# A change to a kernel

A Trainium2 kernel in Tile for eight cores. Each change is traced through the code before it is run; then its result is given, and at the end why.

## The inputs

From the reference program:

~~~python
kernel_name = 'mk_seq_preln_d1_jaxref_r8_77fbf1'
_drawn_inputs = setup_float32
def setup_float32(seed: int=0):
    np.random.seed(seed)
    _w = jnp.asarray
    def _L0_attn_setup():
        import jax, jax.numpy as jnp
        import numpy as np
        N_HEADS = 16
        key = jax.random.key(0)
        ks = jax.random.split(key, 9)
        B, S, D = (2, 256, 256)
        s = 0.02
        return {'X': jax.random.normal(ks[0], (B, S, D), jnp.float32), 'Wq': jax.random.normal(ks[1], (D, D), jnp.float32) * s, 'bq': jax.random.normal(ks[2], (D,), jnp.float32) * s, 'Wk': jax.random.normal(ks[3], (D, D), jnp.float32) * s, 'bk': jax.random.normal(ks[4], (D,), jnp.float32) * s, 'Wv': jax.random.normal(ks[5], (D, D), jnp.float32) * s, 'bv': jax.random.normal(ks[6], (D,), jnp.float32) * s, 'Wo': jax.random.normal(ks[7], (D, D), jnp.float32) * s, 'bo': jax.random.normal(ks[8], (D,), jnp.float32) * s}
    _L0_attn_in = _L0_attn_setup()
    def _L0_ffn_setup():
        import jax, jax.numpy as jnp
        import numpy as np
        K_TOP = 2
        key = jax.random.key(0)
        k0, k1, k2 = jax.random.split(key, 3)
        B, S, D, E, F = (4, 256, 256, 8, 256)
        x = jax.random.normal(k0, (B, S, D), dtype=jnp.float32)
        Wr = jax.random.normal(k1, (D, E), dtype=jnp.float32) * 0.02
        We = jax.random.normal(k2, (E, D, F), dtype=jnp.float32) * 0.02
        be = jnp.zeros((E, F), dtype=jnp.float32)
        return {'x': x, 'Wr': Wr, 'We': We, 'be': be}
    _L0_ffn_in = _L0_ffn_setup()
    _d = {'L0_attn_X': _L0_attn_in['X'], 'L0_attn_Wq': _L0_attn_in['Wq'], 'L0_attn_bq': _L0_attn_in['bq'], 'L0_attn_Wk': _L0_attn_in['Wk'], 'L0_attn_bk': _L0_attn_in['bk'], 'L0_attn_Wv': _L0_attn_in['Wv'], 'L0_attn_bv': _L0_attn_in['bv'], 'L0_attn_Wo': _L0_attn_in['Wo'], 'L0_attn_bo': _L0_attn_in['bo'], 'L0_ffn_Wr': _L0_ffn_in['Wr'], 'L0_ffn_We': _L0_ffn_in['We'], 'L0_ffn_be': _L0_ffn_in['be']}
    _x0 = _d['L0_attn_X']
    _d['L0_attn_X'] = jax.random.normal(jax.random.fold_in(jax.random.key(0), 1), (1, 2048, 256), dtype=_x0.dtype)
    del _x0
    return _d
def setup_float32(seed=0):
    import zlib
    import numpy as np
    out = dict(_drawn_inputs(seed))
    spreads = {'L0_ffn_be': (0.0, 0.1)}
    factors = {'L0_attn_Wq': 8.0,
     'L0_attn_bq': 8.0,
     'L0_attn_Wk': 8.0,
     'L0_attn_bk': 8.0,
     'L0_attn_Wv': 4.347,
     'L0_attn_bv': 2.722}
    for name, (base, spread) in spreads.items():
        noise = np.random.default_rng([zlib.crc32(name.encode()), seed]).standard_normal(out[name].shape)
        drawn = base * np.exp(spread * noise) if base else spread * noise
        out[name] = jnp.asarray(drawn.astype(out[name].dtype))
    for name, factor in factors.items():
        out[name] = (out[name] * factor).astype(out[name].dtype)
    return out
def setup_inputs():
    return {k: jnp.asarray(v).astype(jnp.bfloat16) for k, v in setup_float32(0).items()}
~~~

## The kernel

This version passes the check below. Parts that the changes do not touch are left out, as marked.

~~~python
import math
from concourse import bass, mybir
from concourse.libnrt import CoreAddress, get_dma_mask_from_physical, logical_to_physical_core_id
F32 = mybir.dt.float32
BF16 = mybir.dt.bfloat16
F16 = mybir.dt.float16
I32 = mybir.dt.int32
ACT = mybir.ActivationFunctionType
ALU = mybir.AluOpType
S, D, H, DH, E = 2048, 256, 16, 16, 8
P = 128
EPS = 1e-5
NEG = -1.0e9
SHIFT = 45.0
DEN_LO, DEN_HI = 1.2e-32, 1.0e33
SAFE = P
def input_shard_spec():
    return {}
def kernel(tc, ins, outs):
    nc = tc.nc
    X = ins["L0_attn_X"][0]
    out = outs[0]
    Wq, Wk, Wv, Wo = (ins["L0_attn_W" + n][:] for n in "qkvo")
    bq, bv, bo = (ins["L0_attn_b" + n][:] for n in "qvo")
    Wr, We, be = (ins["L0_ffn_" + n][:] for n in ("Wr", "We", "be"))
# ... lines 26 to 34 left out
def body(tc, nc, X, out, attn_w, attn_b, ffn, cp, wp, scp, oap, wkp):
    Wq, Wk, Wv, Wo = attn_w
    bq, bv, bo = attn_b
    Wr, We, be = ffn
    V, A, G, T, SP = nc.vector, nc.scalar, nc.gpsimd, nc.tensor, nc.sync
    A.preload_act_table_set("natural_log_exp_and_others")
    xq = [cp.tile([P, D], BF16, name=f"xq{t}") for t in range(2)]
    xk = [cp.tile([P, 4, D], BF16, name="xk0")]
    xs = {n: cp.tile([P, D], BF16, name="xs" + n) for n in ("near", "far")}
    w_sb = {n: cp.tile([P, 2, D], BF16, name=f"w{n}") for n in "qkvo"}
    bqc = cp.tile([P, 2], BF16, name="bqc")
    bvb = cp.tile([P, D], BF16, name="bvb")
    boT = cp.tile([P, 2], BF16, name="boT")
    bo_z = cp.tile([P, D], BF16, name="bo_z")
    wr_sb = cp.tile([P, 2, E], BF16, name="wr_sb")
    we_sb = cp.tile([P, 2, E, D], BF16, name="we_sb")
    be_sb = cp.tile([2 * E, D], BF16, name="be_sb")
    sel = cp.tile([2 * E, E, P], F16, name="sel")
# ... lines 53 to 55 left out
    def wsrc(w):
        return w.rearrange("(a p) d -> p a d", p=P)
    A.dma_start(out=w_sb["q"][:], in_=wsrc(Wq))
    A.dma_start(out=xk[0][:, 0, :], in_=Xk[0][:, 0, :])
    A.dma_start(out=w_sb["k"][:], in_=wsrc(Wk))
# ... lines 61 to 75 left out
    warm = cp.tile([P, 512], BF16, name="warm")
    G.memset(warm[:], 0.0)
    identf = cp.tile([P, P], F16, name="identf")
    identb = cp.tile([P, P], BF16, name="identb")
    for t in (identb, identf):
        G.memset(t[:], 0.0)
        G.affine_select(out=t[:], in_=t[:], compare_op=ALU.not_equal, fill=1.0, base=0,
                        pattern=[[-1, P]], channel_multiplier=1)
    epst = cp.tile([P, 1], F32, name="epst")
    mhalf = cp.tile([P, 1], F32, name="mhalf")
    half = cp.tile([P, 1], F32, name="half")
    for tile, value in ((epst, EPS), (mhalf, -0.5), (half, 0.5)):
        G.memset(tile[:], value)
    hsel = cp.tile([P, 4, 1], F32, name="hsel")
# ... lines 90 to 92 left out
        G.affine_select(out=hsel[sl], in_=hsel[sl], compare_op=ALU.is_ge, fill=0.0, base=0,
                        pattern=[[-16, 4], [0, 1]], channel_multiplier=1)
        G.affine_select(out=hsel[sl], in_=hsel[sl], compare_op=ALU.is_ge, fill=0.0, base=15,
                        pattern=[[16, 4], [0, 1]], channel_multiplier=-1)
    bqf = cp.tile([P, 2], F32, name="bqf")
    W0 = P + 8
    mt = cp.tile([P, W0], F32, name="mt")
    kind = cp.tile([P, P], BF16, name="kind")
    qind = cp.tile([P, 4, 16], BF16, name="qind")
# ... lines 102 to 105 left out
        G.affine_select(out=mt[sl], in_=mt[sl], compare_op=ALU.is_ge, fill=NEG, base=7,
                        pattern=[[-1, W0]], channel_multiplier=8)
        G.affine_select(out=qind[sl], in_=qind[sl], compare_op=ALU.not_equal, fill=1.0, base=0,
                        pattern=[[0, 4], [-1, 16]], channel_multiplier=1)
    gpid = G.partition_id()
    G.tensor_copy(out=kind[:], in_=mt[:, bass.ds(7 - gpid, P)])
    G.tensor_copy(out=bqf[:], in_=bqc[:])
    vp = [cp.tile([P, 4, H, 32], BF16, name="vp0")]
    kT_own = {n: cp.tile([P, 2, P], F16, name="kT_own_" + n) for n in xs}
    vp_own = {n: cp.tile([P, H, 32], BF16, name="vp_own_" + n) for n in xs}
    kT_all = {n: cp.tile([P, 8, 2 * P], F16, name="kT_all_" + n) for n in xs}
    vp_all = {n: cp.tile([P, 8, H * 32], BF16, name="vp_all_" + n) for n in xs}
# ... lines 118 to 121 left out
    mine = [cp.tile([P, D], BF16, name=f"mine{t}") for t in range(2)]
    every = [cp.tile([P, 7, D], BF16, name=f"every{t}") for t in range(2)]
    V.memset(vp[0][:, :, :, 16:32], 1.0)
    row0 = cp.tile([P, P], BF16, name="row0")
    ones = cp.tile([P, 1], F16, name="ones")
    G.memset(ones[:], 1.0)
    ok = [cp.tile([P, 4, 4, 1], F16, name=f"ok{t}") for t in range(2)]
    flag = [cp.tile([1, 1], I32, name=f"flag{t}") for t in range(2)]
    wT = {n: cp.tile([P, 2, D], BF16, name=f"wT{n}") for n in "qkvo"}
    def transpose_w(n, eng, early=False):
        if early:
            ps = scp.tile([P, 2, 2, D], BF16, name="sc")[:, 0]
        else:
            ps = wkp.tile([P, 2, D], BF16, name="wk")[:]
        for a in range(2):
            for b in range(2):
                T.transpose(ps[:, b, a * P:(a + 1) * P], w_sb[n][:, a, b * P:(b + 1) * P], identb[:])
        evac(eng, wT[n][:], ps)
    def evac(eng, dst, src):
        if eng is A:
            A.copy(out=dst, in_=src)
        else:
            V.tensor_copy(out=dst, in_=src)
    def stats(*pairs):
        sts = [wp.tile([P, 6], F32, name="st1", bufs=8) for _ in pairs]
        for st, (_, src) in zip(sts, pairs):
            V.bn_stats(out=st[:], in_=src)
        for st, (dst, _) in zip(sts, pairs):
            V.bn_aggr(out=dst, in_=st[:])
    class Norm:
        def __init__(self, n, name):
            self.mv = cp.tile([P, n, 2], F32, name="mv" + name)
            self.r = cp.tile([P, n], F32, name="r" + name)
            self.nm = cp.tile([P, n], F32, name="n" + name)
        def rstd_part(self, lo, hi):
            r = self.r[:, lo:hi]
            G.tensor_scalar(out=r, in0=self.mv[:, lo:hi, 1], scalar1=EPS, scalar2=None, op0=ALU.add)
            G.tensor_tensor(out=r, in0=r, in1=mhalf[:].to_broadcast([P, hi - lo]), op=ALU.pow)
        def nmr(self):
            G.tensor_tensor(out=self.nm[:], in0=self.mv[:, :, 0], in1=self.r[:], op=ALU.mult)
            G.tensor_scalar(out=self.nm[:], in0=self.nm[:], scalar1=-1.0, scalar2=None, op0=ALU.mult)
        def rstd(self, eng=G):
            if eng is G:
                self.rstd_part(0, self.mv.shape[1])
            else:
                A.activation(self.r[:], self.mv[:, :, 1], ACT.Ln, bias=epst[:, 0:1])
                A.activation(self.r[:], self.r[:], ACT.Exp, scale=-0.5)
        def apply(self, eng, i, dst, src):
            if eng is G:
                G.tensor_scalar(out=dst, in0=src, scalar1=self.r[:, i:i + 1], scalar2=self.nm[:, i:i + 1],
                                op0=ALU.mult, op1=ALU.add)
            else:
                eng.tensor_scalar(out=dst, in0=src, scalar1=self.mv[:, i, 0:1], scalar2=self.r[:, i:i + 1],
                                  op0=ALU.subtract, op1=ALU.mult)
    n_first = Norm(2, "f")
    n_k1 = Norm(1, "k01")
# ... lines 178 to 180 left out
    xqh = [cp.tile([P, D], F16, name=f"xqh{t}") for t in range(2)]
    xqT = [cp.tile([P, 2, P], F16, name=f"xqT{t}") for t in range(2)]
    qz = [[cp.tile([P, 4, P], F16, name=f"qz{t}{ch}") for ch in range(2)] for t in range(2)]
    def q_T(t):
        ps = wkp.tile([P, 2, P], F16, name="wk")
        for b in range(2):
            T.transpose(ps[:, b, :], xqh[t][:, b * P:(b + 1) * P], identf[:])
        V.tensor_copy(out=xqT[t][:], in_=ps[:])
    def q_proj(t):
        ps = wkp.tile([P, 2, 1, P], F32, name="wk")
        for ch in range(2):
            for b in range(2):
                T.matmul(ps[:, ch, 0, :], lhsT=wT["q"][:, b, ch * P:(ch + 1) * P], rhs=xqT[t][:, b, :],
                         start=(b == 0), stop=(b == 1))
        return ps
    def q_pad(t, ch, ps):
        V.scalar_tensor_tensor(
            out=qz[t][ch][:], in0=ps[:, ch].to_broadcast([P, 4, P]), scalar=bqf[:, ch:ch + 1],
            in1=hsel[:].to_broadcast([P, 4, P]), op0=ALU.add, op1=ALU.mult)
    xh = [[cp.tile([P, D], F16, name=f"xh{j}") for j in range(4 * q, 4 * q + 4)] for q in range(1)]
    xT = [cp.tile([P, 2, 4 * P], F16, name=f"xT{q}") for q in range(1)]
    kT = [cp.tile([P, 2, 4 * P], F16, name=f"kT{q}") for q in range(1)]
    def key_T(q, lo, hi, eng=V):
        n = hi - lo
        ps = wkp.tile([P, 2, n * P], F16, name="wk")
        for i in range(n):
            for b in range(2):
                T.transpose(ps[:, b, i * P:(i + 1) * P], xh[q][lo + i][:, b * P:(b + 1) * P], identf[:])
        evac(eng, xT[q][:, :, lo * P:hi * P], ps[:])
    def key_k(q, ch, lo=0, hi=4, eng=V):
        chs = [ch] if ch is not None else [0, 1]
        n = hi - lo
        ps = wkp.tile([P, len(chs), n * P], F32, name="wk")
        for i, c in enumerate(chs):
            for b in range(2):
                T.matmul(ps[:, i], lhsT=wT["k"][:, b, c * P:(c + 1) * P], rhs=xT[q][:, b, lo * P:hi * P],
                         start=(b == 0), stop=(b == 1))
        evac(eng, kT[q][:, chs[0]:chs[-1] + 1, lo * P:hi * P], ps[:])
    def key_v(q, lo, hi):
        n = hi - lo
        ps = wkp.tile([P, n, H, DH], F32, name="wk")
        for i in range(n):
            for b in range(2):
                T.matmul(ps[:, i], lhsT=xT[q][:, b, (lo + i) * P:(lo + i + 1) * P], rhs=wT["v"][:, b, :],
                         start=(b == 0), stop=(b == 1))
        V.tensor_tensor(
            out=vp[q][:, lo:hi, :, 0:16], in0=ps[:],
            in1=bvb[:].rearrange("p (o h d) -> p o h d", o=1, d=DH).to_broadcast([P, n, H, DH]), op=ALU.add)
    xh_own = {n: cp.tile([P, D], F16, name="xh_own_" + n) for n in xs}
    xT_own = {n: cp.tile([P, 2, P], F16, name="xT_own_" + n) for n in xs}
    def own_stats(n):
        stats((n_own[n].mv[:, 0, :], xs[n][:]))
        n_own[n].rstd()
        G.memset(vp_own[n][:, :, 16:32], 1.0)
    def own_norm(n):
        n_own[n].apply(V, 0, xh_own[n][:], xs[n][:])
    def own_T(n):
        ps = wkp.tile([P, 2, P], F16, name="wk")
        for b in range(2):
            T.transpose(ps[:, b, :], xh_own[n][:, b * P:(b + 1) * P], identf[:])
        V.tensor_copy(out=xT_own[n][:], in_=ps[:])
    def own_k(n):
        ps = wkp.tile([P, 2, P], F32, name="wk")
        for c in range(2):
            for b in range(2):
                T.matmul(ps[:, c], lhsT=wT["k"][:, b, c * P:(c + 1) * P], rhs=xT_own[n][:, b, :],
                         start=(b == 0), stop=(b == 1))
        V.tensor_copy(out=kT_own[n][:], in_=ps[:])
    def own_v(n):
        ps = wkp.tile([P, H, DH], F32, name="wk")
        for b in range(2):
            T.matmul(ps[:], lhsT=xT_own[n][:, b, :], rhs=wT["v"][:, b, :], start=(b == 0), stop=(b == 1))
        V.tensor_tensor(out=vp_own[n][:, :, 0:16], in0=ps[:], in1=bvb[:].rearrange("p (h d) -> p h d", d=DH),
                        op=ALU.add)
    spin_ps = []
    def spin(n, width=512):
        ps = spin_ps[-1]
        for _ in range(n * 512 // width):
            T.matmul(ps[:, 0:width], lhsT=warm[:, 0:P], rhs=warm[:, 0:width], start=True, stop=True,
                     skip_group_check=True)
    def keep_warm(n, tile, start=False):
        for _ in range(n):
            T.matmul(tile[:, 2:4], lhsT=warm[:, 0:P], rhs=warm[:, 0:256].rearrange("p (a b) -> p a b", a=2),
                     start=start, stop=True, skip_group_check=True)
    spin_ps.append(oap.tile([P, 4, P], F32, name="oacc1")[:].rearrange("p a b -> p (a b)"))
    spin(5, 32)
    stats((n_first.mv[:, 1, :], xk[0][:, 0, :]))
    transpose_w("q", A, True)
    stats((n_first.mv[:, 0, :], xq[0][:]))
    n_first.rstd(A)
    transpose_w("k", A, True)
    stats((n_k1.mv[:, 0, :], xk[0][:, 1, :]))
    n_k1.rstd()
# ... lines 274 to 285 left out
    q_pad(0, 0, ps_q)
    key_k(0, None, 0, 1, A)
    q_pad(0, 1, ps_q)
    G.memset(bo_z[:], 0.0)
# ... lines 290 to 293 left out
    cen = cp.tile([P, 2, D], BF16, name="cen")
    ov = out[0].rearrange("(t p c) d -> t p c d", t=2, c=8)
    opened = {}
    colls = {
        "keys": tc.collective(replica_groups=[list(range(8))], sems=2,
                              shared_outs=[d[n][:] for n in xs for d in (kT_all, vp_all)]),
        "rows": tc.collective(replica_groups=[list(range(8))], sems=2, shared_outs=[e[:] for e in every]),
    }
    def open_coll(name):
        opened[name] = colls[name].__enter__()
    def close_coll(name):
        colls[name].__exit__(None, None, None)
    def zero_slots(t):
        G.memset(every[t][:], 0.0)
    increments = {n: 0 for n in xs}
    def share_k(n):
        cc = opened["keys"]
        increments[n] += cc.remote_dma_broadcast_einops(
            kT_all[n][:], kT_own[n][:].rearrange("p c k -> p (c k)"), remote_sem=cc.sems[n == "far"],
            repeat="R p f -> S p R f")
    def share_v(n):
        cc = opened["keys"]
        increments[n] += cc.remote_dma_broadcast_einops(
            vp_all[n][:], vp_own[n][:].rearrange("p h d -> p (h d)"), remote_sem=cc.sems[n == "far"],
            repeat="R p f -> S p R f")
    def receive(n):
        cc = opened["keys"]
        cc.wait_inc(cc.sems[n == "far"], increments[n], acquire=[kT_all[n][:], vp_all[n][:]])
    def centering():
        G.memset(cen[:], -1.0 / D)
        for a in range(2):
            G.affine_select(out=cen[:, a], in_=cen[:, a], compare_op=ALU.not_equal, fill=1.0 - 1.0 / D, base=P * a,
                            pattern=[[-1, D]], channel_multiplier=1)
    def selectors():
        G.memset(sel[:], 0.0)
        G.affine_select(out=sel[:], in_=sel[:], compare_op=ALU.not_equal, fill=1.0, base=-E,
                        pattern=[[-1, E], [0, P]], channel_multiplier=1)
    def send(t):
        cc = opened["rows"]
        for arm in tc.SwitchCoreId([mybir.EngineType.Pool], n=128):
            rank = arm.logical % 8
            base = arm.logical - rank
            dst = logical_to_physical_core_id(base, arm.node_id_4)
            if rank:
                peer = CoreAddress.from_physical(dst)
                cc.remote_dma(
                    every[t][:, rank - 1, :], mine[t][:], remote_sem=cc.sems[t], pid=peer.pnc,
                    routing_id=peer.rid, dma_engine_mask=get_dma_mask_from_physical(arm.pa.phys, dst))
            else:
                cc.wait_entry_barrier(synchronizes=[every[t][:]])
                inc = 0
                for r in range(1, 8):
                    src = logical_to_physical_core_id(base + r, arm.node_id_4)
                    inc += get_dma_mask_from_physical(src, dst).bit_count()
                cc.wait_inc(cc.sems[t], inc, acquire=[every[t][:]])
    oacc = [oap.tile([P, 4, P], F32, name=f"oacc{t}") for t in range(2)]
    def head_of(g, m):
        return (g // 2) * 8 + 2 * m + (g % 2)
    def one(t, j):
        w = P - max(16 * j - P * t, 0)
        return [(t, j, w, (0, 1))] if w <= 64 else [(t, j, w, (0,)), (t, j, w, (1,))]
    def mix(*blocks):
        return [u for b in blocks for u in b]
# ... lines 357 to 360 left out
    def scores(u):
# ... lines 362 to 364 left out
        ps = scp.tile([P, 2, 512], F32, name="sc")
        for ci, ch in enumerate(chs):
            for rt in range(2):
                rows = slice(64 * rt, 64 * rt + 64)
                o = ps[:, rt, ci * 4 * w:(ci + 1) * 4 * w].rearrange("p (a w) -> p a w", w=w)
                if j < 4:
                    keys = kT[0][rows, ch, jj * P:(jj + 1) * P]
                else:
                    keys = kT_of["near"][rows, j - 4, ch, :] if j < 8 else kT_of["far"][rows, j - 8, ch, :]
                T.matmul(o, lhsT=keys, rhs=qz[t][ch][rows, :, P - w:P],
                         start=(ci == 0), stop=not diag, skip_group_check=True)
                if diag:
                    T.matmul(o[:, :, 0:16], lhsT=kind[rows, :], rhs=qind[rows, :, :],
                             start=False, stop=True, skip_group_check=True)
        units_ps[u] = ps
        if u >= 2:
            exps(u)
    units_ps = {}
    def exps(u):
        t, j, w, chs = units[u]
        ps = units_ps.pop(u)
        n = len(chs)
        pt = wp.tile([P, 2, 4 * n * w], BF16, name="pt", bufs=12)
        A.activation(pt[:], ps[:, :, 0:4 * n * w], ACT.Exp, scale=0.25, bias=-SHIFT)
        ptiles[u] = pt
    started = set()
    def pv(u):
        t, j, w, chs = units[u]
        q, jj = divmod(j, 4)
        pt = ptiles.pop(u)
        if j < 4:
            vals = vp[0][:, j]
        else:
            vals = vp_of["near"][:, j - 4] if j < 8 else vp_of["far"][:, j - 8]
        for ci, ch in enumerate(chs):
            for gi in range(2):
                for m in range(4):
                    rt, a = m // 2, 2 * (m % 2) + gi
                    key = (t, m)
                    lo = ci * 4 * w + a * w
                    T.matmul(oacc[t][32 * m:32 * m + 32, 2 * ch + gi, P - w:P],
                             lhsT=vals[:, head_of(2 * ch + gi, m), :], rhs=pt[:, rt, lo:lo + w],
                             start=key not in started, stop=True, skip_group_check=True)
                    started.add(key)
    class Tail:
        def __init__(self, t, tag=""):
            self.t = t
            self.tag = tag
            mk = lambda shape, dt, name: cp.tile(shape, dt, name=f"{name}_{t}{tag}")
            self.tr = {}
            self.oT = mk([P, 2, P], BF16, "oT")
            self.x2 = mk([P, D], F32, "x2")
            self.mv = mk([P, 2], F32, "mv")
            self.rs = mk([P, 1], F32, "rs")
            self.sd = mk([P, 1], F32, "sd")
            self.ve = mk([P, 1], F32, "ve")
            self.x2T = mk([P, 2, P], F16, "x2T")
            self.mx = mk([P, 8], F32, "mx")
            self.sub = mk([P, E + 6], F32, "sub")
            self.top = mk([P, 8], F32, "top")
# ... lines 425 to 429 left out
            self.ng = 2 * E if not t and not tag else E
            self.numS = mk([P, self.ng], F16, "numS")
            self.den = mk([P, 1], F32, "den")
            self.rd = mk([P, 1], F32, "rd")
            self.gT = mk([self.ng, P], F16, "gT")
        def norm(self, b0, b1, tr=None):
            t, n = self.t, b1 - b0
            given = tr is not None
            if not given:
                tr = cp.tile([P, 4, n, 32], F32, name=f"tr{t}{b0}")
            rec = cp.tile([P, 4, n, 1], F32, name=f"rec{t}{b0}{self.tag}")
            on = cp.tile([P, 2, n, 2, 16], BF16, name=f"on{t}{b0}{self.tag}")
            if given:
                pass
            elif n == 4:
                V.transpose(out=tr[:].rearrange("p g b r -> p (g b r)"),
                            in_=oacc[t][:].rearrange("p g q -> p (g q)"))
            else:
                V.transpose(out=tr[:].rearrange("p g b r -> p g (b r)"), in_=oacc[t][:, :, 32 * b0:32 * b1])
            V.reciprocal(out=rec[:], in_=tr[:, :, :, 16:17])
            self.tr[b0] = tr
            for gp in range(2):
                V.tensor_tensor(
                    out=on[:, gp].rearrange("p b g d -> p g b d"), in0=tr[:, 2 * gp:2 * gp + 2, :, 0:16],
                    in1=rec[:, 2 * gp:2 * gp + 2].to_broadcast([P, 2, n, 16]), op=ALU.mult)
            if n == 4:
                V.transpose(out=self.oT[:].rearrange("p g q -> p (g q)"),
                            in_=on[:].rearrange("p h b g d -> p (h b g d)"))
            else:
                V.transpose(out=self.oT[:, :, 32 * b0:32 * b1], in_=on[:].rearrange("p h b g d -> p h (b g d)"))
        def check(self, b0, b1):
            den = self.tr[b0][:, :, :, 16:17]
            dst = ok[self.t][:, :, b0:b1]
            V.scalar_tensor_tensor(out=dst, in0=den, scalar=DEN_HI, in1=den, op0=ALU.min, op1=ALU.is_equal)
            V.scalar_tensor_tensor(out=dst, in0=den, scalar=DEN_LO, in1=dst, op0=ALU.is_ge, op1=ALU.mult)
        def pre_outT(self, pool, name):
            self.psT_t = pool.tile([P, 4, P], F32, name=name)
            self.psT = self.psT_t[:, 0:2]
            for b in range(2):
                sl = slice(b * P, (b + 1) * P)
                T.matmul(self.psT[:, b], lhsT=xqc[self.t][:, sl], rhs=identf[:], start=(b == 0), stop=False,
                         skip_group_check=True)
                for a in range(2):
                    T.matmul(self.psT[:, b], lhsT=cen[:, a, sl], rhs=boT[:, a:a + 1].to_broadcast([P, P]),
                             start=False, stop=False, skip_group_check=True)
        def projT(self):
            for b in range(2):
                for gp in range(2):
                    T.matmul(self.psT[:, b], lhsT=woc[:, gp, b * P:(b + 1) * P], rhs=self.oT[:, gp, :],
                             start=False, stop=(gp == 1), skip_group_check=True)
        def evacT(self, eng=V):
            evac(eng, self.x2T[:], self.psT)
        def pre_out(self, ps):
            self.psa = ps
            T.matmul(self.psa, lhsT=identb[:], rhs=xq[self.t][:], start=True, stop=False)
            T.matmul(self.psa, lhsT=row0[:], rhs=bo_z[:], start=False, stop=False)
        def proj(self):
            for gp in range(2):
                T.matmul(self.psa, lhsT=self.oT[:, gp, :], rhs=wT["o"][:, gp, :], start=False, stop=(gp == 1))
        def stat(self):
            stats((self.mv[:], self.psa))
        def keep(self, eng=V):
            evac(eng, self.x2[:], self.psa)
        def rstd(self, eng=G):
            if eng is A:
                A.activation(self.ve[:], self.mv[:, 1:2], ACT.Ln, bias=epst[:, 0:1])
                A.activation(self.rs[:], self.ve[:], ACT.Exp, scale=-0.5)
                A.activation(self.sd[:], self.ve[:], ACT.Exp, scale=0.5)
                return
            G.tensor_scalar(out=self.ve[:], in0=self.mv[:, 1:2], scalar1=EPS, scalar2=None, op0=ALU.add)
            for out, power in ((self.rs, mhalf), (self.sd, half)):
                G.tensor_tensor(out=out[:], in0=self.ve[:], in1=power[:], op=ALU.pow)
        def logits(self):
            ps = wkp.tile([P, 64], F32, name="wk")
            self.psl = ps[:, 0:E]
            self.psg = ps[0:1, 16:32]
            for b in range(2):
                T.matmul(self.psl, lhsT=self.x2T[:, b, :], rhs=wr_sb[:, b, :],
                         start=(b == 0), stop=(b == 1))
        def count(self):
            T.matmul(self.psg, lhsT=ones[:], rhs=ok[self.t][:].rearrange("p g b o -> p (g b o)"),
                     start=True, stop=True)
        def guard(self):
            V.tensor_reduce(out=flag[self.t][:], in_=self.psg, op=ALU.min, axis=mybir.AxisListType.X)
        def route_a(self):
            V.max(out=self.mx[:], in_=self.psl)
            V.tensor_scalar(out=self.sub[:, 0:E], in0=self.psl, scalar1=self.mx[:, 0:1], scalar2=None,
                            op0=ALU.subtract)
            V.tensor_scalar(out=self.top[:, 0:2], in0=self.mx[:, 0:2], scalar1=self.mx[:, 0:1], scalar2=None,
                            op0=ALU.subtract)
            V.match_replace(out=self.rep[:], in_to_replace=self.top[:], in_values=self.sub[:], imm_value=2.0)
        def route_b(self):
            A.activation(self.el[:], self.sub[:, 0:E], ACT.Exp, scale=self.rs[:, 0:1])
        def route_c(self):
            V.scalar_tensor_tensor(out=self.num[:], in0=self.rep[:, 0:E], scalar=2.0, in1=self.el[:],
                                   op0=ALU.is_equal, op1=ALU.mult)
            G.tensor_tensor(out=self.numS[:, 0:E], in0=self.num[:], in1=self.sd[:].to_broadcast([P, E]), op=ALU.mult)
            if self.ng > E:
                G.tensor_copy(out=self.numS[:, E:self.ng], in_=self.num[:])
        def route_d(self):
            V.tensor_reduce(out=self.den[:], in_=self.num[:], op=ALU.add, axis=mybir.AxisListType.X)
            V.reciprocal(out=self.rd[:], in_=self.den[:])
            V.tensor_tensor(out=self.rd[:], in0=self.rd[:], in1=self.rs[:], op=ALU.mult)
        def gate_T(self, eng=V, ps=None):
            if ps is None:
                ps = wkp.tile([self.ng, P], F16, name="wk")[:]
            T.transpose(ps, self.numS[:], identf[:])
            evac(eng, self.gT[:], ps)
        def expert_mm(self, ep, ps):
            for b in range(2):
                T.matmul(ps, lhsT=self.x2T[:, b, :],
                         rhs=we_sb[:, b, 2 * ep:2 * ep + 2, :].rearrange("p e f -> p (e f)"),
                         start=(b == 0), stop=(b == 1))
        def bias_mm(self, ps, start=True):
            T.matmul(ps, lhsT=self.gT[:], rhs=be_sb[0:self.ng], start=start, stop=True, skip_group_check=True)
    woc = cp.tile([P, 2, D], F16, name="woc")
    xqc = [cp.tile([P, D], F16, name=f"xqc{t}") for t in range(2)]
    nmean = [cp.tile([P, 1], F32, name=f"nmean{t}") for t in range(2)]
    def center_x(t):
        mean = (n_first if t == 0 else n_q1).mv[:, 0, 0:1]
        G.tensor_scalar(out=nmean[t][:], in0=mean, scalar1=-1.0, scalar2=None, op0=ALU.mult)
        G.tensor_scalar(out=xqc[t][:], in0=xq[t][:], scalar1=nmean[t][:, 0:1], scalar2=None, op0=ALU.add)
    def center_w():
        ps = wkp.tile([P, 2, D], F32, name="wk")
        for b in range(2):
            for a in range(2):
                T.matmul(ps[:, b], lhsT=w_sb["o"][:, a, b * P:(b + 1) * P], rhs=cen[:, a], start=(a == 0),
                         stop=(a == 1))
        V.tensor_copy(out=woc[:], in_=ps[:])
    tails = [Tail(0), Tail(1)]
    t0, t1 = tails
    def pre_outT_of(tl):
        tl.pre_outT(oap, "oacc0")
    def pre_out_of(tl):
        tl.pre_out(wkp.tile([P, D], F32, name="wk")[:])
    def projT_of(tl):
        tl.projT()
        tl.evacT()
    def proj_of(tl):
        if tl.tag:
            pre_out_of(tl)
        tl.proj()
        tl.stat()
        tl.keep()
    def logits_of(tl):
        tl.logits()
        if not tl.tag:
            tl.count()
        tl.route_a()
        if not tl.tag:
            tl.guard()
    def gates_of(tl):
        tl.route_b()
        tl.route_c()
        tl.route_d()
    def bias_of(tl):
        ps = wkp.tile([P, D], F32, name="wk")
        tl.bias_mm(ps[:])
        if tl.t and tl.tag:
            V.tensor_tensor(out=gsum[0], in0=ps[:], in1=tl.acc[:], op=ALU.add)
            V.tensor_copy(out=t1.rd[:], in_=tl.rd[:])
            V.tensor_copy(out=t1.x2[:], in_=tl.x2[:])
            return
        nxt = wp.tile([P, D], F32, name="acc")
        V.tensor_tensor(out=nxt[:], in0=ps[:], in1=tl.acc[:], op=ALU.add)
        V.scalar_tensor_tensor(out=mine[tl.t][:], in0=nxt[:], scalar=tl.rd[:, 0:1], in1=tl.x2[:],
                               op0=ALU.mult, op1=ALU.add)
    def expert_of(tl, ep):
        ps_t = oap.tile([P, 4, P], F32, name=f"oacc{1 - tl.t if tl.tag else 0}")
        ps = ps_t[:].rearrange("p a b -> p (a b)").rearrange("p (e f) -> p e f", f=D)
        tl.expert_mm(ep, ps.rearrange("p e f -> p (e f)"))
        for k in range(2):
            e = 2 * ep + k
            nxt = wp.tile([P, D], F32, name="acc")
            if e == 0:
                V.tensor_scalar(out=nxt[:], in0=ps[:, k, :], scalar1=tl.num[:, 0:1], scalar2=None, op0=ALU.mult)
            else:
                V.scalar_tensor_tensor(out=nxt[:], in0=ps[:, k, :], scalar=tl.num[:, e:e + 1], in1=tl.acc[:],
                                       op0=ALU.mult, op1=ALU.add)
            tl.acc = nxt
    gb = cp.tile([P, E, 1, P], F16, name="gb")
    xg = cp.tile([P, E, 2, P], F16, name="xg")
    t0_ps = []
    def gates_over_rows(lo):
        ps = wkp.tile([P, 4, 1, P], F32, name="wk")
        for e in range(lo, lo + 4):
            T.matmul(ps[:, e - lo, 0], lhsT=sel[:, e], rhs=t0.gT[:], start=True, stop=True)
        V.tensor_copy(out=gb[:, lo:lo + 4], in_=ps[:])
    def gate_inputs(lo):
        V.tensor_tensor(out=xg[:, lo:lo + 4], in0=t0.x2T[:].unsqueeze(1).to_broadcast([P, 4, 2, P]),
                        in1=gb[:, lo:lo + 4].to_broadcast([P, 4, 2, P]), op=ALU.mult)
    def gated_bias():
        tile = oap.tile([P, 4, P], F32, name="oacc0")
        t0_ps.extend((tile[:].rearrange("p a b -> p (a b)")[:, 0:D], tile))
        t0.bias_mm(t0_ps[0])
    def gated_experts(lo, hi):
        for e in range(lo, hi):
            for b in range(2):
                T.matmul(t0_ps[0], lhsT=xg[:, e, b, :], rhs=we_sb[:, b, e, :], start=False,
                         stop=(e == E - 1 and b == 1), skip_group_check=True)
    def gated_sum():
        V.scalar_tensor_tensor(out=mine[0][:], in0=t0_ps[0], scalar=t0.rd[:, 0:1], in1=t0.x2[:],
                               op0=ALU.mult, op1=ALU.add)
    def exact(t):
        with tc.sbuf_pool(name=f"exact{t}", bufs=1) as xp:
            exact_body(t, xp)
    def exact_body(t, xp):
        wide = (t + 1) * 1024
        mtx = xp.tile([P, wide + 8], F32, name=f"mtx{t}")
        mask = xp.tile([P, wide], F32, name=f"mask{t}")
        G.memset(mtx[:], 0.0)
        G.affine_select(out=mtx[:], in_=mtx[:], compare_op=ALU.is_ge, fill=NEG, base=7 + 1024 * t,
                        pattern=[[-1, wide + 8]], channel_multiplier=8)
        G.tensor_copy(out=mask[:], in_=mtx[:, bass.ds(7 - gpid, wide)])
        qa = xp.tile([P, 2, 4, P], F16, name=f"qa{t}")
        for ch in range(2):
            G.tensor_copy(out=qa[:, ch], in_=qz[t][ch][:])
        tr = cp.tile([P, 4, 4, 32], F32, name=f"trx{t}")
        scx = scp.tile([P, 2, 512], F32, name="sc")
        with tc.For_i(0, 2) as ch:
            with tc.For_i(0, 2) as gi:
                qs = xp.tile([P, 2, 1, P], F16, name=f"qs{t}")
                ks = xp.tile([P, 1, wide], F16, name=f"ks{t}")
                vs = xp.tile([P, wide // P, 1, 4, 1, 32], BF16, name=f"vs{t}")
# ... lines 654 to 669 left out
                acc = oap.tile([P, 4, P], F32, name=f"oacc{1 - t}")
                for m in range(4):
                    rt = m // 2
                    rows = slice(64 * rt, 64 * rt + 64)
                    sx = xp.tile([P, wide], F32, name=f"sx{t}")
                    for i in range(t + 1):
                        ps = scx
                        for k in range(2):
                            T.matmul(ps[:, k], lhsT=qs[rows, m % 2, 0, :],
                                     rhs=ks[rows, 0, 512 * (2 * i + k):512 * (2 * i + k + 1)], start=True, stop=True)
                        V.tensor_tensor(
                            out=sx[:, 1024 * i:1024 * i + 1024], in0=ps[:].rearrange("p a b -> p (a b)"),
                            in1=mask[:, 1024 * i:1024 * i + 1024], op=ALU.add)
                    top = xp.tile([P, 1], F32, name="topx")
                    V.tensor_reduce(out=top[:], in_=sx[:], op=ALU.max, axis=mybir.AxisListType.X)
                    V.tensor_scalar(out=top[:], in0=top[:], scalar1=-0.25, scalar2=None, op0=ALU.mult)
                    px = xp.tile([P, wide], BF16, name=f"px{t}")
                    A.activation(px[:], sx[:], ACT.Exp, scale=0.25, bias=top[:, 0:1])
                    for i in range(wide // 512):
                        ps = wkp.tile([P, 4, P], BF16, name="wk")
                        for k in range(4):
                            T.transpose(ps[:, k], px[:, 512 * i + P * k:512 * i + P * k + P], identb[:])
                        pT = xp.tile([P, 4, P], BF16, name="pTx")
                        V.tensor_copy(out=pT[:], in_=ps[:])
                        for k in range(4):
                            T.matmul(acc[32 * m:32 * m + 32, 0, :],
                                     lhsT=vs[:, 4 * i + k, 0, m, 0, :], rhs=pT[:, k],
                                     start=(i == 0 and k == 0), stop=True, skip_group_check=True)
                V.transpose(out=tr[:, bass.ds(2 * ch + gi, 1)].rearrange("p g b r -> p (g b r)"), in_=acc[:, 0, :])
        tl = Tail(t, "x")
        tl.norm(0, 4, tr)
        tl.pre_outT(oap, f"oacc{1 - t}")
        tl.projT()
        tl.evacT()
        proj_of(tl)
        tl.rstd()
        logits_of(tl)
        gates_of(tl)
        for ep in range(4):
            expert_of(tl, ep)
        tl.gate_T()
        bias_of(tl)
    five = (mybir.EngineType.SP, mybir.EngineType.PE, mybir.EngineType.DVE, mybir.EngineType.Activation, mybir.EngineType.Pool)
    safe_of = {}
    gsum = []
    def load_flag(t):
        safe_of[t] = nc.values_load(flag[t][:], engines=five, min_val=0, max_val=P)
    def fallback(t):
        safe = safe_of[t]
        with tc.If(safe >= SAFE, preferred_fallthrough_block=False) as is_safe:
            pass
        with is_safe.Else():
            exact(t)
    bg = {}
    def at(p, f, *a):
        bg.setdefault(p, []).append((f, a))
    def q1_proj():
        ps = q_proj(1)
        q_pad(1, 0, ps)
        q_pad(1, 1, ps)
    for p, (mid, end) in {
        1: ([(own_T, "near"), (q_T, 1)], [(own_k, "near"), (q1_proj,), (share_k, "near"), (centering,)]),
        2: ([(own_v, "near"), (share_v, "near"), (center_x, 0), (center_x, 1)], []),
        3: ([(key_v, 0, 0, 2)], [(key_v, 0, 2, 4), (own_stats, "far"), (selectors,)]),
        4: ([(own_norm, "far")], []),
        5: ([(own_T, "far"), (transpose_w, "o", V)], [(receive, "near")]),
        6: ([(own_k, "far"), (share_k, "far")], []),
        7: ([(own_v, "far"), (share_v, "far")], []),
        8: ([(center_w,)], [(t0.norm, 0, 4), (t0.check, 0, 4)]),
        9: ([(pre_out_of, t0)], []),
        10: ([(pre_outT_of, t0)], [(receive, "far")]),
        11: ([(projT_of, t0), (proj_of, t0), (t0.rstd,)], [(logits_of, t0)]),
        12: ([(t0.route_b,), (t0.route_c,), (t0.route_d,)], [(t0.gate_T,), (close_coll, "keys")]),
        13: ([(gates_over_rows, 0), (gate_inputs, 0), (gates_over_rows, 4), (gate_inputs, 4)],
             [(zero_slots, 0), (zero_slots, 1), (open_coll, "rows")]),
        14: ([(gated_bias,), (gated_experts, 0, 1)], []),
        15: ([(gated_experts, 1, 2)], []),
        16: ([(gated_experts, 2, 3)], []),
        17: ([(load_flag, 0)], [(t1.norm, 0, 2), (t1.check, 0, 2)]),
    }.items():
        for part, steps in enumerate((mid, end)):
            for f, *a in steps:
                at(2 * p + part, f, *a)
    scores(0)
    exps(0)
    key_T(0, 1, 2)
    spin(1, 128)
    scores(1)
    exps(1)
    for i in (2, 3):
        n_k0.apply(V, i - 2, xh[0][i][:], xk[0][:, i, :])
    key_k(0, None, 1, 2)
    open_coll("keys")
    stats((n_q1.mv[:, 0, :], xq[1][:]))
    n_q1.rstd()
# ... lines 765 to 776 left out
    for p in range(1, n_u // 2):
        for u in (2 * p + 2, 2 * p + 3):
            if u < n_u:
                scores(u)
            if u % 2 == 0:
                for f, a in bg.pop(2 * p, []):
                    f(*a)
                if p in warming:
                    keep_warm(warming[p], wkp.tile([P, 4, P], F32, name="wk") if p < 10 else t0.psT_t,
                              p < 10)
        if p == n_u // 2 - 1:
            gated_experts(3, 6)
        for u in lagging.get(p, (2 * p, 2 * p + 1)):
            pv(u)
            if u == n_u - 2:
                gated_experts(6, 8)
                gated_sum()
        for f, a in bg.pop(2 * p + 1, []):
            f(*a)
    t1.pre_out(scp.tile([P, 2, 512], F32, name="sc")[:, 0, 0:D])
    t1.pre_outT(oap, "oacc0")
    t1.norm(2, 4)
    fallback(0)
    send(0)
    SP.dma_start(out=ov[0][:, 0:1], in_=mine[0][:].rearrange("p (o d) -> p o d", o=1))
    SP.dma_start(out=ov[0][:, 1:8], in_=every[0][:])
    keep_warm(5, t1.psT_t)
    t1.projT()
    t1.proj()
    t1.evacT(A)
    t1.stat()
    t1.check(2, 4)
    t1.rstd(A)
    t1.logits()
    def bank(ps):
        return ps.rearrange("p (e f) -> p e f", f=D)
    pse = []
    for ep in range(4):
        if ep == 2:
            ps = oap.tile([P, 4, P], F32, name="oacc0")[:].rearrange("p a b -> p (a b)")
        elif ep == 1:
            ps = scp.tile([P, 2, 512], F32, name="sc")[:, 0]
        else:
            ps = wkp.tile([P, 512], F32, name="wk")[:]
        pse.append(bank(ps))
        if ep == 3:
            t1.route_b()
            t1.keep(A)
            t1.route_c()
            t1.guard()
        t1.expert_mm(ep, ps)
        if ep == 0:
            t1.route_a()
            t1.count()
    gsum.append(oap.tile([P, 4, P], F32, name="oacc1")[:].rearrange("p a b -> p (a b)")[:, 0:D])
    tmp = [cp.tile([P, D], BF16, name=f"tmp{e}") for e in range(E)]
    gT_ps = scp.tile([P, 2, 1024], F16, name="sc")[0:E, 0, 0:P]
    acc = None
    T.transpose(gT_ps, t1.numS[:], identf[:])
    for k in range(4):
        ea, ev = (0, 1, 4, 5)[k], (2, 3, 6, 7)[k]
        A.activation(tmp[ea][:], pse[ea // 2][:, ea % 2, :], ACT.Copy, scale=t1.num[:, ea:ea + 1])
        if acc is None:
            V.tensor_scalar(out=tmp[ev][:], in0=pse[ev // 2][:, ev % 2, :], scalar1=t1.num[:, ev:ev + 1],
                            scalar2=None, op0=ALU.mult)
        else:
            V.scalar_tensor_tensor(out=tmp[ev][:], in0=pse[ev // 2][:, ev % 2, :], scalar=t1.num[:, ev:ev + 1],
                                   in1=acc[:], op0=ALU.mult, op1=ALU.add)
        acc = tmp[ev]
        T.matmul(gsum[0], lhsT=identb[:], rhs=tmp[ea][:], start=(k == 0), stop=False, skip_group_check=True)
        if k == 1:
            A.copy(out=t1.gT[:], in_=gT_ps)
        if k == 2:
            t1.bias_mm(gsum[0], start=False)
    T.matmul(gsum[0], lhsT=identb[:], rhs=acc[:], start=False, stop=True, skip_group_check=True)
    load_flag(1)
    t1.route_d()
    fallback(1)
    V.scalar_tensor_tensor(out=mine[1][:], in0=gsum[0], scalar=t1.rd[:, 0:1], in1=t1.x2[:],
                           op0=ALU.mult, op1=ALU.add)
    send(1)
    close_coll("rows")
    SP.dma_start(out=ov[1][:, 0:1], in_=mine[1][:].rearrange("p (o d) -> p o d", o=1))
    SP.dma_start(out=ov[1][:, 1:8], in_=every[1][:])
~~~

## The check

Each version is built for the chip and then run in the instruction-level simulator with its race detector on. The run must end, and the outputs must be finite and agree with the reference within bounds. A version can fail by a data race, a semaphore race, a deadlock, NaN or inf, wrong values, a read of memory that it has not written, or a refusal by the build. The simulator fills memory that was never written with NaN and refuses most reads of bytes that still belong to an earlier tile. Tile gives a tile its slot at its first write; tiles of one tag take their slots in the order in which the code first writes them, while other ready work may be reordered; a deadlock over slots is found when the kernel is built.

## Change 1, to the kernel above

~~~diff
--- before.py
+++ after.py
@@ -412,6 +412,7 @@
             self.tag = tag
             mk = lambda shape, dt, name: cp.tile(shape, dt, name=f"{name}_{t}{tag}")
             self.tr = {}
+            self.psg = None
             self.oT = mk([P, 2, P], BF16, "oT")
             self.x2 = mk([P, D], F32, "x2")
             self.mv = mk([P, 2], F32, "mv")
@@ -459,11 +460,13 @@
                 V.transpose(out=self.oT[:, :, 32 * b0:32 * b1], in_=on[:].rearrange("p h b g d -> p h (b g d)"))
         def check(self, b0, b1):
             den = self.tr[b0][:, :, :, 16:17]
-            dst = ok[self.t][:, :, b0:b1]
-            V.scalar_tensor_tensor(out=dst, in0=den, scalar=DEN_HI, in1=den, op0=ALU.min, op1=ALU.is_equal)
-            V.scalar_tensor_tensor(out=dst, in0=den, scalar=DEN_LO, in1=dst, op0=ALU.is_ge, op1=ALU.mult)
-        def pre_outT(self, pool, name):
-            self.psT_t = pool.tile([P, 4, P], F32, name=name)
+            low = cp.tile([P, 4, b1 - b0, 1], F16, name=f"low{self.t}{b0}")
+            high = cp.tile([P, 4, b1 - b0, 1], F16, name=f"high{self.t}{b0}")
+            G.tensor_scalar(out=low[:], in0=den, scalar1=DEN_LO, scalar2=None, op0=ALU.is_ge)
+            G.tensor_scalar(out=high[:], in0=den, scalar1=DEN_HI, scalar2=None, op0=ALU.is_le)
+            G.tensor_tensor(out=ok[self.t][:, :, b0:b1], in0=low[:], in1=high[:], op=ALU.mult)
+        def pre_outT(self, bank):
+            self.psT_t = bank
             self.psT = self.psT_t[:, 0:2]
             for b in range(2):
                 sl = slice(b * P, (b + 1) * P)
@@ -502,7 +505,8 @@
         def logits(self):
             ps = wkp.tile([P, 64], F32, name="wk")
             self.psl = ps[:, 0:E]
-            self.psg = ps[0:1, 16:32]
+            if self.psg is None:
+                self.psg = ps[0:1, 16:32]
             for b in range(2):
                 T.matmul(self.psl, lhsT=self.x2T[:, b, :], rhs=wr_sb[:, b, :],
                          start=(b == 0), stop=(b == 1))
@@ -559,7 +563,7 @@
     tails = [Tail(0), Tail(1)]
     t0, t1 = tails
     def pre_outT_of(tl):
-        tl.pre_outT(oap, "oacc0")
+        tl.pre_outT(oap.tile([P, 4, P], F32, name="oacc0")[:])
     def pre_out_of(tl):
         tl.pre_out(wkp.tile([P, D], F32, name="wk")[:])
     def projT_of(tl):
@@ -628,8 +632,9 @@
                 T.matmul(t0_ps[0], lhsT=xg[:, e, b, :], rhs=we_sb[:, b, e, :], start=False,
                          stop=(e == E - 1 and b == 1), skip_group_check=True)
     def gated_sum():
-        V.scalar_tensor_tensor(out=mine[0][:], in0=t0_ps[0], scalar=t0.rd[:, 0:1], in1=t0.x2[:],
-                               op0=ALU.mult, op1=ALU.add)
+        ffn = cp.tile([P, D], F32, name="ffn0")
+        A.activation(ffn[:], t0_ps[0], ACT.Copy, scale=t0.rd[:, 0:1])
+        G.tensor_tensor(out=mine[0][:], in0=ffn[:], in1=t0.x2[:], op=ALU.add)
     def exact(t):
         with tc.sbuf_pool(name=f"exact{t}", bufs=1) as xp:
             exact_body(t, xp)
@@ -698,7 +703,7 @@
                 V.transpose(out=tr[:, bass.ds(2 * ch + gi, 1)].rearrange("p g b r -> p (g b r)"), in_=acc[:, 0, :])
         tl = Tail(t, "x")
         tl.norm(0, 4, tr)
-        tl.pre_outT(oap, f"oacc{1 - t}")
+        tl.pre_outT(oap.tile([P, 4, P], F32, name=f"oacc{1 - t}")[:])
         tl.projT()
         tl.evacT()
         proj_of(tl)
@@ -739,13 +744,12 @@
         9: ([(pre_out_of, t0)], []),
         10: ([(pre_outT_of, t0)], [(receive, "far")]),
         11: ([(projT_of, t0), (proj_of, t0), (t0.rstd,)], [(logits_of, t0)]),
-        12: ([(t0.route_b,), (t0.route_c,), (t0.route_d,)], [(t0.gate_T,), (close_coll, "keys")]),
-        13: ([(gates_over_rows, 0), (gate_inputs, 0), (gates_over_rows, 4), (gate_inputs, 4)],
-             [(zero_slots, 0), (zero_slots, 1), (open_coll, "rows")]),
-        14: ([(gated_bias,), (gated_experts, 0, 1)], []),
-        15: ([(gated_experts, 1, 2)], []),
-        16: ([(gated_experts, 2, 3)], []),
-        17: ([(load_flag, 0)], [(t1.norm, 0, 2), (t1.check, 0, 2)]),
+        12: ([], [(t0.route_b,), (t0.route_c,), (t0.route_d,), (close_coll, "keys")]),
+        13: ([(t0.gate_T,)], [(zero_slots, 0), (zero_slots, 1), (open_coll, "rows")]),
+        14: ([(gates_over_rows, 0), (gate_inputs, 0), (gates_over_rows, 4), (gate_inputs, 4)], []),
+        15: ([(gated_bias,)], []),
+        16: ([(gated_experts, 0, 1)], []),
+        17: ([(gated_experts, 1, 2), (load_flag, 0)], [(t1.norm, 0, 2), (t1.check, 0, 2)]),
     }.items():
         for part, steps in enumerate((mid, end)):
             for f, *a in steps:
@@ -785,28 +789,33 @@
                     keep_warm(warming[p], wkp.tile([P, 4, P], F32, name="wk") if p < 10 else t0.psT_t,
                               p < 10)
         if p == n_u // 2 - 1:
-            gated_experts(3, 6)
+            gated_experts(2, 4)
         for u in lagging.get(p, (2 * p, 2 * p + 1)):
             pv(u)
             if u == n_u - 2:
-                gated_experts(6, 8)
-                gated_sum()
+                gated_experts(4, 5)
         for f, a in bg.pop(2 * p + 1, []):
             f(*a)
-    t1.pre_out(scp.tile([P, 2, 512], F32, name="sc")[:, 0, 0:D])
-    t1.pre_outT(oap, "oacc0")
+    out_ps = scp.tile([P, 2, 512], F32, name="sc")
+    t1.pre_out(out_ps[:, 0, 0:D])
+    t1.pre_outT(out_ps[:, 1].rearrange("p (a b) -> p a b", a=4))
     t1.norm(2, 4)
+    t1.check(2, 4)
+    gated_experts(5, 8)
+    gated_sum()
     fallback(0)
     send(0)
     SP.dma_start(out=ov[0][:, 0:1], in_=mine[0][:].rearrange("p (o d) -> p o d", o=1))
     SP.dma_start(out=ov[0][:, 1:8], in_=every[0][:])
-    keep_warm(5, t1.psT_t)
+    keep_warm(2, t1.psT_t)
     t1.projT()
     t1.proj()
     t1.evacT(A)
     t1.stat()
-    t1.check(2, 4)
     t1.rstd(A)
+    gsum_t = oap.tile([P, 4, P], F32, name="oacc1")
+    gsum.append(gsum_t[:].rearrange("p a b -> p (a b)")[:, 0:D])
+    t1.psg = gsum_t[0:1, 2, 0:16]
     t1.logits()
     def bank(ps):
         return ps.rearrange("p (e f) -> p e f", f=D)
@@ -828,27 +837,23 @@
         if ep == 0:
             t1.route_a()
             t1.count()
-    gsum.append(oap.tile([P, 4, P], F32, name="oacc1")[:].rearrange("p a b -> p (a b)")[:, 0:D])
     tmp = [cp.tile([P, D], BF16, name=f"tmp{e}") for e in range(E)]
     gT_ps = scp.tile([P, 2, 1024], F16, name="sc")[0:E, 0, 0:P]
-    acc = None
     T.transpose(gT_ps, t1.numS[:], identf[:])
     for k in range(4):
-        ea, ev = (0, 1, 4, 5)[k], (2, 3, 6, 7)[k]
+        ea, ev = (0, 1, 4, 6)[k], (2, 3, 5, 7)[k]
         A.activation(tmp[ea][:], pse[ea // 2][:, ea % 2, :], ACT.Copy, scale=t1.num[:, ea:ea + 1])
-        if acc is None:
+        if k < 2:
             V.tensor_scalar(out=tmp[ev][:], in0=pse[ev // 2][:, ev % 2, :], scalar1=t1.num[:, ev:ev + 1],
                             scalar2=None, op0=ALU.mult)
         else:
             V.scalar_tensor_tensor(out=tmp[ev][:], in0=pse[ev // 2][:, ev % 2, :], scalar=t1.num[:, ev:ev + 1],
-                                   in1=acc[:], op0=ALU.mult, op1=ALU.add)
-        acc = tmp[ev]
+                                   in1=tmp[k][:], op0=ALU.mult, op1=ALU.add)
         T.matmul(gsum[0], lhsT=identb[:], rhs=tmp[ea][:], start=(k == 0), stop=False, skip_group_check=True)
-        if k == 1:
-            A.copy(out=t1.gT[:], in_=gT_ps)
-        if k == 2:
-            t1.bias_mm(gsum[0], start=False)
-    T.matmul(gsum[0], lhsT=identb[:], rhs=acc[:], start=False, stop=True, skip_group_check=True)
+    A.copy(out=t1.gT[:], in_=gT_ps)
+    T.matmul(gsum[0], lhsT=identb[:], rhs=tmp[5][:], start=False, stop=False, skip_group_check=True)
+    T.matmul(gsum[0], lhsT=identb[:], rhs=tmp[7][:], start=False, stop=False, skip_group_check=True)
+    t1.bias_mm(gsum[0], start=False)
     load_flag(1)
     t1.route_d()
     fallback(1)
~~~

### Trace

1. The hunks in order.
 - `__init__`: adds `self.psg = None`.
 - `check`: new SBUF tiles `low{t}{b0}` and `high{t}{b0}`, three G instructions, `ok[t]` written by G.
 - `pre_outT`: takes an AP instead of a pool and a name.
 - `logits`: sets `psg` only when it is None.
 - `pre_outT_of` and `exact_body`: pass `tile[:]`.
 - `gated_sum`: an A copy into `ffn0`, then a G add into `mine[0]`.
 - Schedule: steps 12 to 17 shifted.
 - Main loop: expert ranges become 2-4 and 4-5, with 5-8 after the loop.
 - Tail of the kernel: `out_ps` (tag "sc") holds `psa` and `psT`; `check(2, 4)` is earlier; two warm matmuls instead of five; `gsum_t` (tag "oacc1") is allocated earlier and also holds `t1.psg`.
 - Final loop: new pairing, `gT` copy and bias moved to the end.

2. `check` on G. `den = self.tr[b0][:, :, :, 16:17]` is SBUF (`tr` is a `cp` tile, shape [128,4,n,32]), so the Trainium skill's rule that GpSimd has no PSUM access is kept. Shapes for t0 are [128,4,4,1] throughout; for t1 they are [128,4,2,1], twice. The names are `low00`, `low10`, `low12` and their `high` twins, so no tile is shared. `low * high` is 1 only for DEN_LO <= den <= DEN_HI; inf fails `is_le`. The old first test, min(den, DEN_HI) == den, is the same predicate. The values 0 and 1 are exact in F16. All three operate lane by lane, and Tile orders the reads of `low` and `high` after their writes.

3. Is every `ok` byte written before `count`? For t0, `check(0, 4)` comes at step 8 end and `count` at 11 end. For t1, (0,2) comes at 17 end and (2,4) after `t1.norm(2, 4)`, both before `t1.count()`. `self.tr[b0]` is set in `norm`, which precedes each check. Closed.

4. The shifted schedule. `t0.rstd` and `logits_of` stay at 11. Routes run at 12 end and write `numS`; `gate_T` at 13 mid reads it and writes `gT`; 14 mid fills `gb[0:4]`, `xg[0:4]`, `gb[4:8]`, `xg[4:8]`; 15 mid `gated_bias` reads `gT`; 16 mid runs expert 0. `rd` comes at 12, before `gated_sum`. `close_coll` for keys still precedes `open_coll("rows")`, with `zero_slots` before it.

5. Expert coverage. With `one`, t=0 gives 8+4 units and t=1 gives 24+4 (the block-order lines are left out; the count follows if each block appears once). Then n_u is 40 and the last p is 19. Ranges are 0-1 at 16, 1-2 at 17, 2-4 at p=19, 4-5 at unit 38, 5-8 after the loop: eight experts, each once. The stop is at e=7. The first matmul in the bank is the bias with `start=True`, so every later one accumulates on set bits.

6. Could `keep_warm` write the old `t0.psT_t` after `gated_bias` takes "oacc0"? `warming` is left out. Moving `gated_bias` from 14 to 15 only lengthens the old tile's admissible life, so a warm-up order valid for 14 stays valid. The argument is now an AP, and `tile[:, 2:4]` slices an AP as it does a tile.

7. `out_ps` is [128,2,512] F32, 4096 bytes per partition, two banks. `psa` is bank 0, columns 0 to 255. `out_ps[:, 1].rearrange("p (a b) -> p a b", a=4)` is [128,4,128], bank 1; `psT` is columns 0 to 255 of it. The Trainium skill states that a first matmul clears bits over its own 2 KiB bank and written quadrants, so `pre_out`'s start leaves bank 1 alone and the reverse. In bank 1, b=0 starts and b=1 begins with clear bits and overwrites. `keep_warm(2, ...)` writes zeros to columns 256 to 511 with start False, which no one reads and which clears nothing. `evacT(A)` reads bank 1 while `stat` reads bank 0: no bank collision.

8. Slots of "sc". `out_ps` lives until `t1.keep(A)` at ep 3, as the previous `pre_out` tile of that tag did. Next come `scx` in `exact(0)`, then the ep 1 tile, then `gT_ps`. By `gT_ps`, all readers of `out_ps` (`evacT`, `stat`, `keep`) stand earlier in the code and none depends on `gT_ps`. No cycle arises.

9. Slots of "oacc0" and "oacc1". `t0_ps` keeps oacc0 until the A copy in `gated_sum`; the next user is ep 2. `exact(0)` uses oacc1 only. For oacc1: `oacc[1]` is last read by `t1.norm(2, 4)`, then come the tiles of `exact(0)`, then `gsum_t`, first written by `count`. `exact(1)` uses oacc0 after the readers of `pse[2]`. `gsum_t` stays live through the final read without blocking any of these.

10. Does `count` in the `gsum` bank lose partial sums? `psg` is `gsum_t[0:1, 2, 0:16]`, columns 256 to 271, and `gsum[0]` is columns 0 to 255 of the same bank. `count` has start True and clears quadrant 0 bits. If it ran after the k=0 matmul, k=1 would overwrite partitions 0 to 31. But `guard` reads `psg` on V, and it precedes the first `gsum` matmul in the code; Tile serializes different engines on one bank within a tensor. So count, guard, k=0 is the order, and k=0's start clears bits, not data already consumed. Closed by that dependency.

11. `logits` for t1 keeps the preset `psg`; t0 and the "x" tails take `ps[0:1, 16:32]`. The t1 "wk" logits tile is freed after `route_a`, before ep 3 needs it. `guard` at ep 3 reads oacc1.

12. `gated_sum`. A reads F32 PSUM, scale is a [128,1] F32 SBUF operand, output is F32 SBUF; G adds two SBUF F32 tiles into BF16. It computes t0_ps*rd + x2 as before. `x2` was written by `keep` at 11. The local name `ffn` hides only the outer parameter inside that function. `send(0)` reads `mine[0]` by remote DMA from Pool: issue after a G add is not completion, but the tracked read of `mine[t][:]` carries the wait. `fallback(0)` may rewrite `mine[0]`, through `bias_of` on V; it comes later in the code, so the write order is tracked too.

13. Final sum. k=0: A tmp0, V tmp2. k=1: tmp1, tmp3. k=2: tmp4, and tmp5 = e5 + tmp[2]. k=3: tmp6, and tmp7 = e7 + tmp[3]. Matmuls add tmp0, 1, 4, 6, then 5 and 7: e0 to e7 once each. Indices `pse[6 // 2][:, 0]` and `pse[5 // 2][:, 1]` are right. BF16 roundings remain of the same kind, with a shorter chain. `gT` is copied before `bias_mm`, which has start False and ends the group.

14. Added space is 1 KiB for `ffn0` plus a few bytes per partition for `low` and `high`; no sum is needed. The riskiest new access is `count` inside the `gsum` bank, closed by `V.tensor_reduce(out=flag[self.t][:], in_=self.psg, ...)` standing between it and the first sum matmul. What remains is acceptance of G's comparison with an F16 result, on which the Trainium skill does not say. No fault was found, so a pass is forecast.

Verdict before the run: it passes the check (chance of passing: 86 in 100).

### Result

The version passed the check.

## Why change 1 passed

A near version deadlocked:

~~~text
concourse.bass_interp.DeadlockException: Deadlock detected!
Tile wk_1521 (needed by I-1459, BassTileConditionalBlock from kernel.py::724) is waiting for a slot of tag 'wk' (without tag= or offset=, a tile's tag is its name) of pool 'wk' (bufs=2); only 1 of that tag's slots is held (by wk_1430), but this control-flow block can't start until as many are free as its body uses.
If the tiles on a line above must be live at the same time, raise bufs= for their tag or give some of them another tag.
Core 0, ins I-1736, BassTileSwitchBlock from kernel.py::333 deadlocked waiting for instruction I-1734, InstTensorScalarPtr from kernel.py::599 to complete in instruction I-1736
[cut]
~~~

From that version to this one:

~~~diff
--- before.py
+++ after.py
@@ -466,6 +466,6 @@
             G.tensor_scalar(out=high[:], in0=den, scalar1=DEN_HI, scalar2=None, op0=ALU.is_le)
             G.tensor_tensor(out=ok[self.t][:, :, b0:b1], in0=low[:], in1=high[:], op=ALU.mult)
-        def pre_outT(self, pool, name):
-            self.psT_t = pool.tile([P, 4, P], F32, name=name)
+        def pre_outT(self, bank):
+            self.psT_t = bank
             self.psT = self.psT_t[:, 0:2]
             for b in range(2):
@@ -564,5 +564,5 @@
     t0, t1 = tails
     def pre_outT_of(tl):
-        tl.pre_outT(oap, "oacc0")
+        tl.pre_outT(oap.tile([P, 4, P], F32, name="oacc0")[:])
     def pre_out_of(tl):
         tl.pre_out(wkp.tile([P, D], F32, name="wk")[:])
@@ -704,5 +704,5 @@
         tl = Tail(t, "x")
         tl.norm(0, 4, tr)
-        tl.pre_outT(oap, f"oacc{1 - t}")
+        tl.pre_outT(oap.tile([P, 4, P], F32, name=f"oacc{1 - t}")[:])
         tl.projT()
         tl.evacT()
@@ -797,6 +797,7 @@
         for f, a in bg.pop(2 * p + 1, []):
             f(*a)
-    t1.pre_out(scp.tile([P, 2, 512], F32, name="sc")[:, 0, 0:D])
-    t1.pre_outT(wkp, "wk")
+    out_ps = scp.tile([P, 2, 512], F32, name="sc")
+    t1.pre_out(out_ps[:, 0, 0:D])
+    t1.pre_outT(out_ps[:, 1].rearrange("p (a b) -> p a b", a=4))
     t1.norm(2, 4)
     t1.check(2, 4)
~~~

The sharpest risk is a PSUM tile held across `fallback(0)`. `t1.pre_outT` fills `psT` before that conditional block, while its reader, `t1.evacT(A)`, stands after it.

The message gives the deciding rule: a control-flow block cannot start until as many slots of a tag are free as its body uses. In the near version `t1.pre_outT(wkp, "wk")` put `psT` in tag `wk`, with `bufs=2`. The message names `wk_1430` as the one held slot. It is that `psT`: in the printed code no other `wk` tile is filled before the block and read after it, and the repair moves this tile alone. The body of `exact(0)` takes `wk` tiles (transposes, `pre_out_of`, `logits`, `gate_T`, `bias_of`) and needs both slots. The block waited for a slot whose reader comes after the block; the `send` switch block then waited on I-1734, at line 599 the write of `mine[0]` in `bias_of`, inside the block.

Here `t1.pre_outT(out_ps[:, 1].rearrange("p (a b) -> p a b", a=4))` puts `psT` in the second bank of the "sc" tile that `pre_out` already held across the block in the original kernel. No `wk` slot spans `fallback(0)`, and the "sc" demand does not grow. The original was protected by "oacc0": `exact(0)` takes only "oacc1" of that pair. That slot now holds `t0_ps` until `gated_sum()`.

Sharing `out_ps` is sound: `psa` and `psT` lie in different 2 KiB banks, and a first matmul clears bits only in its own bank (the PSUM page).

The trace in hindsight. The forecast was right. Steps 7 to 9 decided it: separate banks in `out_ps`, readers of "sc" in code order, and "oacc0" against "oacc1". The gap is that no step counted the `wk` slots held at `fallback(0)` against those the body needs, which is where the near version stopped; steps 8 and 9 followed "sc", "oacc0" and "oacc1" past the blocks in code order, without the block rule. Step 6 rested on the left-out `warming`, and step 5 on left-out block order; its count of 40 units recomputes. The pass settles step 14's doubt about G comparing into F16 for the build and simulator only; a chip is not run.

To carry over. When a change moves a PSUM tile that stays live across a conditional block to another pool tag, count that tag's slots held at the block by tiles that its body does not use against those its body uses, since the block starts only when all that it still needs are free.
